# A change to a kernel

A Trainium2 kernel in raw Bass. Each change is traced through the code before it is run; then its result is given, and at the end why.

## The inputs

The reference program's inputs, by name, type and shape:

~~~text
L0_attn_x: float32 [4, 512, 128]
L0_attn_Wq: float32 [128, 128]
L0_attn_bq: float32 [128]
L0_attn_Wk: float32 [128, 128]
L0_attn_bk: float32 [128]
L0_attn_Wv: float32 [128, 256]
L0_attn_bv: float32 [256]
L0_attn_Wg: float32 [128, 256]
L0_attn_bg: float32 [256]
L0_attn_Wo: float32 [256, 128]
L0_attn_bo: float32 [128]
L0_ffn_wqkv: float32 [2, 128, 1536]
L0_ffn_q_scale: float32 [2, 64]
L0_ffn_k_scale: float32 [2, 64]
L0_ffn_wo: float32 [2, 512, 128]
L0_ffn_ln_g: float32 [2, 128]
L0_ffn_ln_b: float32 [2, 128]
L0_ffn_w1: float32 [2, 128, 682]
L0_ffn_b1: float32 [2, 682]
L0_ffn_w2: float32 [2, 341, 128]
L0_ffn_b2: float32 [2, 128]
L1_attn_Wk: float32 [128, 128]
L1_attn_Wq: float32 [128, 128]
L1_attn_Wv: float32 [128, 128]
L1_attn_Wo: float32 [128, 128]
L1_attn_bo: float32 [128]
L1_attn_kln_g: float32 [8]
L1_attn_kln_b: float32 [8]
L1_attn_qln_g: float32 [8]
L1_attn_qln_b: float32 [8]
L1_ffn_w1_w: float32 [512, 128]
L1_ffn_w1_s: float32 [512]
L1_ffn_w2_w: float32 [512, 128]
L1_ffn_w2_s: float32 [512]
L1_ffn_h1_w: float32 [512, 512]
L1_ffn_h1_s: float32 [512]
L1_ffn_h2_w: float32 [512, 512]
L1_ffn_h2_s: float32 [512]
L1_ffn_w3_w: float32 [128, 512]
L1_ffn_w3_s: float32 [128]
~~~

## The kernel

This version passes the check below. Parts that the changes do not touch are left out, as marked.

~~~python
from contextlib import ExitStack
import concourse.bass as bass
from concourse import mybir
ALU = mybir.AluOpType
ACT = mybir.ActivationFunctionType
F32 = mybir.dt.float32
F32R = mybir.dt.float32r
I32 = mybir.dt.int32
BF16 = mybir.dt.bfloat16
AX = mybir.AxisListType.X
P = 128
S = 512
NT = 4
G = 8
D = 128
H1, K1, V1 = 16, 8, 16
H2, D2, WIN = 8, 64, 64
# ... lines 18 to 22 left out
    at, out = 0, {}
# ... lines 24 to 34 left out
ROWS, ROWS_WIDTH = offsets(
    [("bvg1", 512), ("bo1", D), ("b2_0", D), ("b2_1", D), ("bo3", D), ("s3", D),
     ("g3", 256), ("b3", 256), ("qs0", 256), ("qs1", 256)])
CONSTS, CONSTS_WIDTH = offsets(
    [("ident", 128), ("rot1", 4 * S), ("headmask", H1), ("statemask", H1 * (V1 + 1)), ("chunkdecay", 1),
# ... lines 40 to 45 left out
def build(nc, x, wts, rows, consts, out):
    with ExitStack() as ctx:
# ... lines 48 to 56 left out
        hT = sb("x_features", [P, 2, S + 1])
# ... lines 58 to 65 left out
        qS = sb("q_strips", [P, 2, S], F32R)
        qS2 = sb("q_strips_shifted", [P, 2, S], F32R)
        kS = sb("k_strips", [P, 3, S], F32R)
# ... lines 69 to 74 left out
        def carve(sizes):
            offs, end = offsets(sizes)
            assert end <= ARENA, end
            return {k: arena[:, a:a + w] for k, (a, w) in offs.items()}
# ... lines 79 to 85 left out
            a, n = CONSTS[name]
            return C[:, a:a + n]
        ident = c_("ident")
        VW = H1 * (V1 + 1)
        a1 = carve([("qT", 2 * S), ("kT", 2 * S), ("scaled", 4 * S), ("v", G * VW), ("gate", G * 256),
                    ("kM", 2 * S), ("state", 2 * VW), ("statetmp", VW), ("on", 256), ("cen", 512), ("sq", 256),
                    ("cg", 512), ("y", 512), ("yT", 512), ("z", 256), ("den", 16), ("mu", 16), ("gvar", 32),
                    ("grstd", 32), ("qx", 2048), ("PT", 2 * 2048)])
        qT1 = a1["qT"].rearrange("p (b s) -> p b s", b=2)
        kT1 = a1["kT"].rearrange("p (b s) -> p b s", b=2)
        scaled1 = a1["scaled"].rearrange("p (k s) -> p k s", k=4)
        v1 = a1["v"].rearrange("p (g h d) -> p g h d", g=G, h=H1)
        gate1 = a1["gate"].rearrange("p (g d) -> p g d", g=G)
        kM1 = a1["kM"].rearrange("p (g d) -> p g d", g=G)
        state = a1["state"].rearrange("p (b d) -> p b d", b=2)
        cen1 = a1["cen"].rearrange("p (i h d) -> p i h d", i=2, h=H1)
        on1 = a1["on"].rearrange("p (h d) -> p h d", h=H1)
        sq1 = a1["sq"].rearrange("p (h d) -> p h d", h=H1)
        cg1 = a1["cg"].rearrange("p (i h d) -> p i h d", i=2, h=H1)
        y1 = a1["y"].rearrange("p (i d) -> p i d", i=2)
        yT1 = a1["yT"].rearrange("p (i d) -> p i d", i=2)
        z1 = a1["z"].rearrange("p (i d) -> p i d", i=2)
        gvar1 = a1["gvar"].rearrange("p (i d) -> p i d", i=2)
        grstd1 = a1["grstd"].rearrange("p (i d) -> p i d", i=2)
# ... lines 110 to 119 stand in the diff
        swapped2 = a2["qk"][:, 3072:4096]
        gel2 = a2["qk"][:, 0:1024].rearrange("p (i d) -> p i d", i=2)
        hh2 = a2["qk"][:, 1024:4096].rearrange("p (b k s) -> p b k s", b=2, k=3)
        qT2 = a2["qT"].rearrange("p (i m d) -> p i m d", i=2, m=4)
        sm2 = a2["sm"].rearrange("p (i h j) -> p i h j", i=2, h=H2)
        PT2 = a2["PT"].rearrange("p (i h j) -> p i h j", i=2, h=H2)
        vA2 = a2["vA"].rearrange("p (i h d) -> p i h d", i=4, h=H2)
        vS2 = a2["vS"].rearrange("p (i h d) -> p i h d", i=4, h=H2)
        o2 = a2["o"].rearrange("p (i h d) -> p i h d", i=2, h=H2)
        oT2 = a2["oT"].rearrange("p (i m d) -> p i m d", i=2, m=4)
        hn2 = a2["hn"].rearrange("p (i d) -> p i d", i=2)
        ss2 = a2["ss"].rearrange("p (i d) -> p i d", i=2)
        rn2 = a2["rn"].rearrange("p (i d) -> p i d", i=2)
        a3 = carve([("QS", G * S), ("PT0", 4 * S), ("PT1", 4 * S), ("PT2", 2 * S), ("KS", G * S), ("vp", G * S),
                    ("oS", 512), ("oN", G * D), ("cen", 1024), ("sq", 512), ("z", 256), ("ss", 32), ("t", 128),
                    ("rs", 128), ("mx", 32), ("r", 16)])
        PT3 = [a3[n].rearrange("p (h d) -> p h d", h=4) for n in ("PT0", "PT1", "PT2")]
        QS = a3["QS"].rearrange("p (g h r) -> p g h r", g=G, h=H3)
        KS = a3["KS"].rearrange("p (g h r) -> p g h r", g=G, h=H3)
        vp = a3["vp"].rearrange("p (g h r) -> p g h r", g=G, h=H3)
        oS3 = a3["oS"]
        oN3 = a3["oN"].rearrange("p (g h d) -> p g h d", g=G, h=H3)
        cen3 = a3["cen"].rearrange("p (i h d) -> p i h d", i=NT, h=32)
        sq3 = a3["sq"].rearrange("p (i h d) -> p i h d", i=2, h=32)
# ... lines 144 to 148 left out
        a4 = carve([("h0", 2 * 4 * S), ("h1", 2 * 4 * S), ("silu", 1024), ("z", 256), ("t", 256)])
# ... lines 150 to 154 left out
        banks = ctx.enter_context(nc.psum_tensor("bank", [P, 8 * 512], F32))
# ... lines 156 to 163 left out
        masks_loaded = sem("masks_loaded")
        masks_ready = sem("masks_ready")
        arrived = sem("arrived")
        go = sem("go")
        settle = sem("settle")
        cleared = []
        def counter(name):
            s = sem(name)
            cleared.append(s)
            return s
        retention_done = counter("retention_done")
        x_next = counter("x_next")
        stored = counter("stored")
        tables_ready = counter("tables_ready")
        dve_step = counter("dve_step")
        pool_step = counter("pool_step")
        pe_xT, xT_ready = counter("pe_xT"), counter("xT_ready")
        var_ready, rstd_ready = counter("var_ready"), counter("rstd_ready")
        xM_ready = counter("xM_ready")
        (pe_qk1, qk1_scaled, qkT_ready, pe_vg, gate_pre, gate_ready, pe_kM, kM_ready, ones_ready, xb1_ready,
         qx_ready, pe_sc, PT1_ready, pe_o1, pe_kv, state_ready, on_ready, cen_ready, gvar_ready, grstd_ready,
         cg_ready, y_ready, pe_yT, yT_ready, pe_wo1, z1_ready) = (counter(n) for n in (
             "pe_qk1", "qk1_scaled", "qkT_ready", "pe_vg", "gate_pre", "gate_ready", "pe_kM", "kM_ready",
             "ones_ready", "xb1_ready", "qx_ready", "pe_sc", "PT1_ready", "pe_o1", "pe_kv", "state_ready",
# ... lines 188 to 198 stand in the diff
        vS_landed = [counter(f"vS_landed{i}") for i in range(4)]
        (strips_blank, centred3, pe_qkv3, cen3_ready, sq3_ready, ss3_read, v3_ready, scaled3, affine3, affine_step,
         strips_ready, pe_qS, pe_kS, qS_ready, kS_ready, pe_A, mx_ready, negmax_ready, pe_qS2, qS2_ready,
         pe_B, E_ready, pe_V, oS_ready, pe_oS, oN_ready, pe_oN, oNT_ready, pe_wo3, z3_ready) = (counter(n) for n in (
             "strips_blank", "centred3", "pe_qkv3", "cen3_ready", "sq3_ready", "ss3_read", "v3_ready", "scaled3",
             "affine3", "affine_step", "strips_ready", "pe_qS", "pe_kS", "qS_ready", "kS_ready", "pe_A", "mx_ready",
             "negmax_ready", "pe_qS2", "qS2_ready", "pe_B", "E_ready", "pe_V", "oS_ready", "pe_oS", "oN_ready",
             "pe_oN", "oNT_ready", "pe_wo3", "z3_ready"))
        xb3_ready = counter("xb3_ready")
        hi_placed = counter("hi_placed")
        kept3 = counter("kept3")
        (pe_f1, pe_f2, silu_ready, h0_ready, pe_h1, h1_ready, pe_h2, h2_ready, pe_w3, z4_scaled, out_ready) = (
            counter(n) for n in ("pe_f1", "pe_f2", "silu_ready", "h0_ready", "pe_h1", "h1_ready", "pe_h2",
                                 "h2_ready", "pe_w3", "z4_scaled", "out_ready"))
        place = {}
        last = [None] * 8
        turn = [0]
        def take(pe, key, until, bank=None):
            if bank is None:
                bank = turn[0] % 7
                turn[0] += 1
            for s, v in last[bank] or []:
                pe.wait_ge(s, v)
            last[bank] = until
            place[key] = bank
            return psum[bank]
        def held(key):
            return psum[place[key]]
# ... lines 227 to 273 left out
        def tile(t):
            return slice(1 + t * P, 1 + (t + 1) * P)
        block = ctx.enter_context(nc.Block())
        @block.tensor
        def _(pe):
            def transposes(bank, sources, n=None):
                for i, src in enumerate(sources):
                    mm = pe.transpose(bank[:, i * P:(i + 1) * P], src, ident)
                return mm
            def features(c, b, ready, count):
                bank = take(pe, ("xT", c), [(xT_ready, c + 1)])
                pe.wait_ge(ready, count)
                transposes(bank, [xM[:, 4 * b + t, :] for t in range(NT)]).then_inc(pe_xT, 1)
            def retention():
                for b in range(2):
                    features(b, b, x_first[b], 16)
                for b in range(2):
                    pe.wait_ge(loaded[0], 16)
                    pe.wait_ge(xT_ready, b + 1)
                    for kind in range(4):
                        i = 4 * b + kind
                        bank = take(pe, ("qk1", i), [(qk1_scaled, i + 1)])
                        pe.matmul(bank[:], w_("qk1")[:, kind * P:(kind + 1) * P], hT[:, b, 1:S + 1],
                                  start=True, stop=True).then_inc(pe_qk1, 1)
                    for t in range(NT):
                        g = 4 * b + t
                        bank = take(pe, ("vg", g), [(gate_pre, g + 1)])
                        pe.matmul(bank[:], hT[:, b, tile(t)], w_("vg1"), start=True, stop=True).then_inc(pe_vg, 1)
                for b in range(2):
                    pe.wait_ge(qkT_ready, 2 * b + 2)
                    bank = take(pe, ("kM", b), [(kM_ready, b + 1)])
                    transposes(bank, [kT1[:, b, t * P:(t + 1) * P] for t in range(NT)]).then_inc(pe_kM, 1)
                def scores(g):
                    b, t = divmod(g, NT)
                    for c in range(4):
                        pe.wait_ge(qx_ready, 4 * g + c + 1)
                        bank = take(pe, ("sc", g, c), [(PT1_ready, 4 * g + c + 1)])
                        pe.matmul(bank[:], kT1[:, b, t * P:(t + 1) * P], qx1[g % 2][:, 4 * c:4 * c + 4, :],
                                  start=True, stop=True).then_inc(pe_sc, 1)
                def outputs(g):
                    b, t = divmod(g, NT)
                    bank = take(pe, ("o1", g), [(on_ready, g + 1)], bank=7)
# ... lines 316 to 321 left out
                    for h in range(H1):
                        if h % 4 == 0:
                            pe.wait_ge(PT1_ready, 4 * g + h // 4 + 1)
                        mm = pe.matmul(bank[:, 17 * h:17 * h + 17], PT1[:, g % 2, h, :], v1[:, g, h, :],
                                       start=(t == 0 and h == 0), stop=(h == H1 - 1), skip_group_check=True)
                    mm.then_inc(pe_o1, 1)
                    if t < NT - 1:
                        bank = take(pe, ("kv", g), [(state_ready, 3 * b + t + 1)])
# ... lines 330 to 333 left out
                def project(g):
                    pe.wait_ge(loaded[1], 16)
                    pe.wait_ge(y_ready, g + 1)
                    bank = take(pe, ("yT", g), [(yT_ready, g + 1)])
                    transposes(bank, [y1[:, g % 2, 0:P], y1[:, g % 2, P:2 * P]]).then_inc(pe_yT, 1)
                    bank = take(pe, ("wo1", g), [(z1_ready, g + 1)])
                    pe.wait_ge(yT_ready, g + 1)
                    for k in range(2):
                        mm = pe.matmul(bank[:, 0:P], yT1[:, g % 2, k * P:(k + 1) * P],
                                       w_("wo1")[:, k * P:(k + 1) * P], start=(k == 0), stop=(k == 1))
                    mm.then_inc(pe_wo1, 1)
                for s in range(G + 3):
                    if s < G:
                        scores(s)
# ... lines 348 to 351 left out
            def window_layer(l):
                src = xM if l == 0 else xi
                for s in range(G + 5):
                    g = s
                    if g < G:
                        n = G * l + g
                        b, t = divmod(g, NT)
                        if t == 0:
                            i = 4 * l + b
                            bank = take(pe, ("hT", i), [(hT_ready, i + 1)])
                            if l == 0:
                                pe.wait_ge(xM_ready, NT * (b + 1))
                            else:
                                pe.wait_ge(xf_ready, NT * (b + 1))
                            transposes(bank, [src[:, 4 * b + j, :] for j in range(NT)]).then_inc(pe_hT, 1)
                            pe.wait_ge(hT_ready, i + 1)
                        for j, (name, done, until) in enumerate((("q", pe_q, (swapped_ready, 2 * n + 1)),
                                                                 ("k", pe_k, (swapped_ready, 2 * n + 2)),
                                                                 ("v", pe_v, (vA_ready, n + 1)))):
                            bank = take(pe, (name, n), [until])
                            pe.matmul(bank[:], hT[:, b, t * P:(t + 1) * P], w_(f"qkv2_{l}")[:, 512 * j:512 * j + 512],
                                      start=True, stop=True).then_inc(done, 1)
                    g = s - 4
                    if 0 <= g < G:
                        n = G * l + g
                        pe.wait_ge(xa_ready, n + 1)
                        bank = take(pe, ("hs", n), [(hs_kept, n + 1)])
                        mm = pe.matmul(bank[:, 0:64], c_("shift"), xi[:, g, 64:P], start=True, stop=(g % NT == 0))
                        if g % NT:
                            mm = pe.matmul(bank[:, 0:64], c_("carry"), xi[:, g - 1, 64:P], start=False, stop=True)
                        mm.then_inc(pe_hs, 1)
                    g = s - 1
                    if 0 <= g < G:
                        n = G * l + g
# ... lines 386 to 392 stand in the diff
                    if 0 <= g < G:
                        n = G * l + g
                        pe.wait_ge(P_ready, n + 1)
                        for c in range(2):
                            bank = take(pe, ("PT", n, c), [(PT2_ready, 2 * n + c + 1)])
                            transposes(bank, [sm2[:, g % 2, 4 * c + i, :] for i in range(4)]).then_inc(pe_PT, 1)
                    g = s - 1
# ... lines 400 to 406 stand in the diff
                            pe.matmul(bank[:].rearrange("p (h j) -> p h j", h=4), ident_bf[:],
                                      band_bf[:, first:first + 1, :].to_broadcast([P, 4, P]),
# ... lines 409 to 418 stand in the diff
                    if 0 <= g < G:
                        n = G * l + g
                        pe.wait_ge(o_ready, 2 * n + 2)
                        bank = take(pe, ("oT", n), [(oT_ready, n + 1)])
                        transposes(bank, [o2[:, g % 2, 2 * i:2 * i + 2, :].rearrange("p h d -> p (h d)")
                                          for i in range(4)]).then_inc(pe_oT, 1)
                    g = s - 2
                    if 0 <= g < G:
                        n = G * l + g
                        pe.wait_ge(vA_ready, n + 1)
                        pe.wait_ge(vS_landed[n % 4], vS_count[n])
                        for c in range(2):
                            pe.wait_ge(PT2_ready, 2 * n + c + 1)
                            bank = take(pe, ("O", n, c), [(o_ready, 2 * n + c + 1)])
                            for i in range(4):
                                h = 4 * c + i
                                for w, v in ((0, vS2), (1, vA2)):
                                    mm = pe.matmul(bank[64 * w:64 * w + 64, 65 * i:65 * i + 65],
                                                   PT2[:, g % 2, h, 64 * w:64 * w + 64], v[:, n % 4, h, :],
                                                   start=True, stop=True)
                            mm.then_inc(pe_O, 1)
                    g = s - 3
                    if 0 <= g < G:
                        n = G * l + g
                        bank = take(pe, ("wo2", n), [(xa_ready, n + 1)])
                        pe.wait_ge(oT_ready, n + 1)
                        for k in range(4):
                            mm = pe.matmul(bank[:, 0:P], oT2[:, g % 2, k, :],
                                           w_(f"wo2_{l}")[:, k * P:(k + 1) * P], start=(k == 0), stop=(k == 3))
                        mm.then_inc(pe_wo2, 1)
# ... lines 449 to 452 left out
            def gelu_layer(l):
                for kb in range(3):
                    widen(l, 1, kb)
                for g in range(G):
# ... lines 457 to 460 left out
                    bank = take(pe, ("w2", n), [(xf_ready, n + 1)])
                    for kb, K in enumerate(KB):
                        mm = pe.matmul(bank[:, 0:P], hh2[0:K, b, kb, t * P:(t + 1) * P],
                                       w_(f"w2_{l}")[0:K, kb * P:(kb + 1) * P], start=(kb == 0), stop=(kb == 2))
                    mm.then_inc(pe_w2, 1)
            def widen(l, b, kb):
                i, K = 3 * (2 * l + b) + kb, KB[kb]
                pe.wait_ge(hT_ready, 4 * l + 2 + b + 1)
                for name, at, done, until in (("wg", HID, pe_wg, gel_ready), ("wa", 0, pe_wa, hh_ready)):
                    bank = take(pe, (name, i), [(until, i + 1)])
                    pe.matmul(bank[0:K, :], w_(f"w1_{l}")[:, at + kb * P:at + kb * P + K],
                              hT[:, b, 1:S + 1], start=True, stop=True).then_inc(done, 1)
            def normed(l, g):
# ... lines 474 to 476 left out
                if t == 0:
                    take(pe, ("hT", i), [(hT_ready, i + 1)], bank=7)
                pe.wait_ge(hn_ready, n + 1)
                mm = pe.transpose(held(("hT", i))[:, t * P:(t + 1) * P], hn2[:, g % 2, :], ident)
                mm.then_inc(pe_hT, 1)
            def causal():
                filled = [0]
                def project(g, bank):
                    b, t = divmod(g, NT)
                    bank = take(pe, ("qkv3", g), [(v3_ready, g + 1)], bank=bank)
                    pe.matmul(bank[:, 0:384], hT[:, b, tile(t)], w_("qkv3"), start=True, stop=True)\
                        .then_inc(pe_qkv3, 1)
                def features3(b):
                    bank = take(pe, ("xT", 2 + b), [(xT_ready, 2 + b + 1)], bank=6)
                    pe.wait_ge(xM_ready, G + NT * (b + 1))
                    transposes(bank, [xM[:, 4 * b + t, :] for t in range(NT)]).then_inc(pe_xT, 1)
                def strip_sources(src, u):
                    b, quad = divmod(u, 4)
                    return [src[:, 4 * b + t, 4 * quad:4 * quad + 4, :].rearrange("p h r -> p (h r)")
                            for t in range(NT)]
                def q_strips(u):
                    pe.wait_ge(strips_ready, NT * (u // 4 + 1))
                    bank = take(pe, ("qS", u), [(qS_ready, u + 1)], bank=6)
                    transposes(bank, strip_sources(QS, u)).then_inc(pe_qS, 1)
                def k_strips(u):
                    bank = take(pe, ("kS", u), [(kS_ready, u + 1)], bank=6)
                    transposes(bank, strip_sources(KS, u)).then_inc(pe_kS, 1)
                def shifted_strips(u):
                    pe.wait_ge(negmax_ready, u + 1)
                    bank = take(pe, ("qS2", u), [(qS2_ready, u + 1)], bank=6)
                    transposes(bank, strip_sources(QS, u)).then_inc(pe_qS2, 1)
                def next_pair(key, until):
                    i = filled[0] % 3
                    filled[0] += 1
                    for n in range(2):
                        take(pe, (key, n), until, bank=2 * i + n)
# ... lines 513 to 517 left out
                def first_pass(fills):
                    for f in fills:
# ... lines 520 to 524 left out
                        for n in range(2):
                            rows = slice(64 * p + 32 * n, 64 * p + 32 * n + 32)
                            for t, at in A_GROUPS[group]:
                                pe.matmul(psum[2 * i + n][:, at:at + (t + 1) * P], qS[rows, u % 2, t * P:(t + 1) * P],
                                          kS[rows, u % 3, 0:(t + 1) * P], start=(at == 0), stop=False,
                                          skip_group_check=True)
                    for f in fills:
                        u, group, p = fill_of(f)
                        for n in range(2):
                            for t, at in A_GROUPS[group]:
                                mm = masked(psum[2 * place["A", f] + n], at + t * P)
                        mm.then_inc(pe_A, 1)
                def second_pass(fills):
                    for f in fills:
# ... lines 539 to 542 left out
                        for n in range(2):
                            rows = slice(64 * p + 32 * n, 64 * p + 32 * n + 32)
                            for t, at in B_GROUPS[group]:
                                mm = pe.matmul(psum[2 * i + n][:, at:at + (NT - t) * P],
                                               kS[rows, u % 3, t * P:(t + 1) * P], qS2[rows, u % 2, t * P:S],
                                               start=(at == 0), stop=True, skip_group_check=True)
                        mm.then_inc(pe_B, 1)
                def values(u, group):
                    b, quad = divmod(u, 4)
                    if group == 0:
                        take(pe, ("o3", u), [(oS_ready, u + 1)], bank=7)
                        pe.wait_ge(v3_ready, NT * (b + 1))
                    pe.wait_ge(kept3, NF * u + 2 * group + 2)
                    for t, at in B_GROUPS[group]:
                        for h in range(4):
                            mm = pe.matmul(psum[7][32 * h:32 * h + 32, t * P:S], vp[:, 4 * b + t, 4 * quad + h, :],
                                           PT3[group][:, h, at:at + (NT - t) * P],
                                           start=(t == 0), stop=(t == 2), skip_group_check=True)
                    mm.then_inc(pe_V, 1)
                def head_outputs(u):
                    bank = take(pe, ("oS", u), [(oN_ready, u + 1)], bank=6)
                    pe.wait_ge(oS_ready, u + 1)
                    transposes(bank, [oS3[:, t * P:(t + 1) * P] for t in range(NT)]).then_inc(pe_oS, 1)
                def gather(b):
                    pe.wait_ge(oN_ready, 4 * (b + 1))
                    bank = take(pe, ("oN", b), [(oNT_ready, b + 1)], bank=6)
                    transposes(bank, [oN3[:, 4 * b + t, :, :].rearrange("p h d -> p (h d)") for t in range(NT)])\
                        .then_inc(pe_oN, 1)
                def finish(g, bank):
                    b, t = divmod(g, NT)
                    pe.wait_ge(oNT_ready, b + 1)
                    bank = take(pe, ("wo3", g), [(z3_ready, g + 1)], bank=bank)
# ... lines 575 to 607 left out
            def mlp():
                for b in range(2):
                    features(4 + b, b, xM_ready, 2 * G + NT * (b + 1))
                for b in range(2):
                    pe.wait_ge(xT_ready, 4 + b + 1)
                    for k in range(4):
                        i = 4 * b + k
                        for name, done, until in (("f1", pe_f1, silu_ready), ("f2", pe_f2, h0_ready)):
                            bank = take(pe, (name, i), [(until, i + 1)])
                            pe.matmul(bank[:], w_(name)[:, k * P:(k + 1) * P], hT[:, b, 1:S + 1],
                                      start=True, stop=True).then_inc(done, 1)
                def wide(name, src, have, done, until, b, ks):
                    pe.wait_ge(have, 4 * (b + 1))
                    for k in ks:
                        i = 4 * b + k
                        bank = take(pe, (name, i), [(until, i + 1)])
                        for c in range(4):
                            mm = pe.matmul(bank[:], w_(name)[:, 512 * c + k * P:512 * c + (k + 1) * P],
                                           src[:, b, c, :], start=(c == 0), stop=(c == 3))
                        mm.then_inc(done, 1)
                def narrow(b):
                    pe.wait_ge(h2_ready, 4 * (b + 1))
                    for t in range(NT):
                        g = NT * b + t
                        bank = take(pe, ("w3", g), [(z4_scaled, g + 1)])
                        for c in range(4):
                            mm = pe.matmul(bank[:, 0:P], h04[:, b, c, t * P:(t + 1) * P],
                                           w_("w3")[:, c * P:(c + 1) * P], start=(c == 0), stop=(c == 3))
                        mm.then_inc(pe_w3, 1)
# ... lines 637 to 662 left out
        def _(dve):
            steps = [0]
            def link(ins):
                steps[0] += 1
                ins.then_inc(dve_step, 1)
# ... lines 668 to 674 left out
            def norm_apply(k, dst, src):
                dve.wait_ge(rstd_ready, k + 1)
                return dve.tensor_scalar(dst, src, meanvar[:, k % 4, 0:1], rstd[:, k % 4:k % 4 + 1],
                                         ALU.subtract, ALU.mult)
            def retention():
# ... lines 680 to 683 left out
                for b in range(2):
                    for kind in range(4):
# ... lines 686 to 689 left out
                        dve.scalar_tensor_tensor(out=scaled1[:, kind, :], in0=held(("qk1", i))[:],
                                                 scalar=w_("bqk1")[:, kind:kind + 1],
                                                 in1=c_("rot1")[:, kind * S:(kind + 1) * S],
# ... lines 693 to 779 left out
            def tables():
# ... lines 781 to 785 left out
                first, last = ROWS["g3"][0], ROWS["b3"][0] + 256
                dve.tensor_scalar(gb3[:], R[:, first:last], float(D) ** -0.25, None, ALU.mult)
                rot2 = c_("rot2").rearrange("p (k t d) -> p k t d", k=4, t=NT)
                for l in range(2):
                    gains = r_(f"qs{l}").rearrange("p (k d) -> p k d", k=4)
                    for k in range(4):
                        ins = dve.tensor_tensor(table2[:, l, k % 2, :, k // 2, :], rot2[:, k, :, :],
                                                gains[:, k:k + 1, :].to_broadcast([P, NT, D2]), ALU.mult)
                ins.then_inc(tables_ready, 1)
# ... lines 795 to 801 left out
            def window_layer(l):
                src = xM if l == 0 else xi
# ... lines 804 to 807 left out
                first = LN2 + G * l
                def shifted_stats(g):
# ... lines 810 to 816 left out
                    norm_stats(first + g, [xi[:, g, 0:64], hn2[:, g % 2, 64:P]])
                def shifted_normed(g):
                    norm_apply(first + g, hn2[:, g % 2, 0:64], xi[:, g, 0:64])
                    norm_apply(first + g, hn2[:, g % 2, 64:P], hn2[:, g % 2, 64:P]).then_inc(hn_ready, 1)
                for s in range(G + 5):
                    g = s
                    if g < G:
# ... lines 824 to 830 left out
                        if n:
                            dve.wait_ge(qn_ready, n)
                        for i, name in enumerate("qk"):
                            raw = held((name, n))[:].rearrange("p (h d) -> p h d", h=H2)
                            plain = straight2[:, 512 * i:512 * i + 512].rearrange("p (h d) -> p h d", h=H2)
                            swap = swapped2[:, 512 * i:512 * i + 512].rearrange("p (h d) -> p h d", h=H2)
                            dve.tensor_tensor(plain, raw, table2[:, l, 0, t, i:i + 1, :].to_broadcast([P, H2, D2]),
                                              ALU.mult)
                            dve.tensor_tensor(swap[:, :, 0:32], raw[:, :, 32:64],
                                              table2[:, l, 1, t, i:i + 1, 0:32].to_broadcast([P, H2, 32]), ALU.mult)
                            dve.tensor_tensor(swap[:, :, 32:64], raw[:, :, 0:32],
                                              table2[:, l, 1, t, i:i + 1, 32:64].to_broadcast([P, H2, 32]),
                                              ALU.mult).then_inc(swapped_ready, 1)
                        if g in FIRST_TILES:
                            dve.wait_ge(swapped_ready, 2 * n + 2)
                            dve.tensor_tensor(straight2, straight2, swapped2, ALU.add).then_inc(rot_ready, 1)
                    if s >= 5:
                        shifted_normed(s - 5)
                    if 4 <= s < G + 4:
                        shifted_stats(s - 4)
                    g = s - 1
                    if 0 <= g < G:
                        n = G * l + g
                        if n >= 2:
                            dve.wait_ge(pe_PT, 2 * (n - 1))
                        for c in range(2):
                            dve.wait_ge(pe_S, 2 * n + c + 1)
                            scores = held(("S", n, c))[:].rearrange("p (h j) -> p h j", h=4)
                            mx = a2["mx"][:, 4 * c:4 * c + 4]
                            link(dve.tensor_reduce(mx, scores, AX, ALU.max))
                            dve.tensor_tensor(sm2[:, g % 2, 4 * c:4 * c + 4, :], scores,
                                              mx.unsqueeze(2).to_broadcast([P, 4, P]), ALU.subtract)\
                                .then_inc(smx_ready, 1)
                    g = s
                    if g < G:
                        n = G * l + g
                        if n >= 2:
                            dve.wait_ge(pe_kT, n - 1)
                        dve.wait_ge(rn_ready, n + 1)
                        dve.wait_ge(rot_ready, n + 1)
                        dve.tensor_tensor(qk2[:, g % 2, :].rearrange("p (h d) -> p h d", d=D2),
                                          straight2.rearrange("p (h d) -> p h d", d=D2),
                                          rn2[:, g % 2, :].unsqueeze(2).to_broadcast([P, 2 * H2, D2]), ALU.mult)\
                            .then_inc(qn_ready, 1)
                    g = s - 2
                    if 0 <= g < G:
                        n = G * l + g
                        if n >= 2:
                            dve.wait_ge(pe_oT, n - 1)
                        for c in range(2):
                            dve.wait_ge(pe_O, 2 * n + c + 1)
                            o = held(("O", n, c))[:, 0:260].rearrange("p (h d) -> p h d", h=4)
                            rs = a2["rs"][:, 4 * c:4 * c + 4].unsqueeze(2)
                            link(dve.reciprocal(rs, o[:, :, D2:D2 + 1]))
                            dve.tensor_tensor(o2[:, g % 2, 4 * c:4 * c + 4, :], o[:, :, 0:D2],
                                              rs.to_broadcast([P, 4, D2]), ALU.mult).then_inc(o_ready, 1)
                    g = s - 3
                    if 0 <= g < G:
                        n = G * l + g
                        dve.wait_ge(pe_wo2, n + 1)
                        dve.tensor_tensor(xi[:, g, :], held(("wo2", n))[:, 0:P], src[:, g, :], ALU.add)\
# ... lines 892 to 912 left out
            def centre_weights():
                qk = w_("qkv3")[:, 0:256].rearrange("p (h d) -> p h d", h=32)
                mean = a2["rn"].unsqueeze(2)
                link(dve.tensor_reduce(a2["rn"], qk, AX, ALU.add))
                link(dve.tensor_scalar(mean, mean, 1.0 / D3, None, ALU.mult))
                dve.tensor_tensor(qk, qk, mean.to_broadcast([P, 32, D3]), ALU.subtract).then_inc(centred3, 1)
            def causal():
# ... lines 920 to 925 left out
                def roots():
                    v, y = a3["z"][:, 0:128], a3["rs"]
                    half, t = a3["z"][:, 128:256], a3["t"]
# ... lines 929 to 931 left out
                    link(dve.tensor_scalar(half, v, -0.5, None, ALU.mult))
                    for _ in range(3):
                        link(dve.tensor_tensor(t, y, y, ALU.mult))
                        link(dve.tensor_tensor(t, t, half, ALU.mult))
                        link(dve.scalar_tensor_tensor(out=y, in0=t, scalar=1.5, in1=y, op0=ALU.add, op1=ALU.mult))
                def scale(g):
                    dve.wait_ge(cen3_ready, g + 1)
                    n, flat = cen3[:, g % NT], cen3[:, g % NT].rearrange("p h d -> p (h d)")
                    ins = dve.tensor_tensor(n, n, rs3[:, g % NT, :].unsqueeze(2).to_broadcast([P, 32, D3]), ALU.mult)
                    if g < NT:
                        link(ins)
                        link(dve.tensor_tensor(flat, flat, gb3[:, 0:256], ALU.mult))
                        dve.tensor_tensor(flat, flat, gb3[:, 256:512], ALU.add).then_inc(affine3, 1)
                    else:
                        ins.then_inc(scaled3, 1)
# ... lines 947 to 954 left out
                def maxima(f):
                    u, group, p = fill_of(f)
                    dve.wait_ge(pe_A, f + 1)
                    scores = pair_view(place["A", f])
                    for t, at in A_GROUPS[group]:
                        ins = dve.tensor_reduce(mx3[:, u % 2, t, 2 * p:2 * p + 2], scores[:, :, at:at + (t + 1) * P],
                                                AX, ALU.max)
                    ins.then_inc(mx_ready, 1)
# ... lines 963 to 1055 left out
        def _(act):
            def evac(dst, src):
                return act.activation(dst, src, ACT.Copy)
            def features(c, b):
                act.wait_ge(pe_xT, c + 1)
                evac(hT[:, b, 1:S + 1], held(("xT", c))[:]).then_inc(xT_ready, 1)
            def retention():
# ... lines 1063 to 1067 left out
                for b in range(2):
                    act.wait_ge(pe_kM, b + 1)
                    evac(kM1[:, 4 * b:4 * b + 4, :].rearrange("p g d -> p (g d)"), held(("kM", b))[:])\
                        .then_inc(kM_ready, 1)
                def expand(g):
# ... lines 1073 to 1075 left out
                    for h in range(H1):
                        if h % 4 == 0 and g >= 2:
                            act.wait_ge(pe_sc, 4 * (g - 2) + h // 4 + 1)
                        ins = act.activation(qx1[g % 2][:, h, :], qT1[:, b, t * P:(t + 1) * P], ACT.Copy,
                                             scale=c_("headmask")[:, h:h + 1])
                        if h % 4 == 3:
                            ins.then_inc(qx_ready, 1)
                expand(0)
                expand(1)
                for s in range(G + 3):
                    if s >= 3:
# ... lines 1087 to 1090 left out
                        evac(yT1[:, g % 2, :], held(("yT", g))[:, 0:256]).then_inc(yT_ready, 1)
                    if s + 2 < G:
                        expand(s + 2)
            def window_layer(l):
                for s in range(G + 3):
                    if s == G + 1:
                        normed_features(l, 0)
                    g = s
                    if g < G:
                        n = G * l + g
                        b, t = divmod(g, NT)
                        if t == 0:
                            i = 4 * l + b
                            act.wait_ge(pe_hT, (2 + G) * l + b + 1)
                            evac(hT[0:64, b, 0:S], held(("hT", i))[0:64, :])
                            evac(hT[64:P, b, 1:S + 1], held(("hT", i))[64:P, :]).then_inc(hT_ready, 1)
                        if n:
                            act.wait_ge(ss_ready, n)
                        for j, (name, done) in enumerate((("q", pe_q), ("k", pe_k))):
                            act.wait_ge(done, n + 1)
                            act.activation(sq2[:, 512 * j:512 * j + 512], held((name, n))[:], ACT.Square)\
                                .then_inc(sq_ready, 1)
                    g = s - 1
                    if 0 <= g < G:
                        n = G * l + g
                        if n >= 2:
                            act.wait_ge(pe_S, 2 * (n - 1))
                        act.wait_ge(pe_qT, n + 1)
                        evac(qT2[:, g % 2].rearrange("p m d -> p (m d)"), held(("qT", n))[:]).then_inc(qT_ready, 1)
                        act.wait_ge(pe_kT, n + 1)
# ... lines 1121 to 1132 stand in the diff
                        if n >= 2:
                            act.wait_ge(pe_O, 2 * (n - 1))
                        for c in range(2):
                            act.wait_ge(pe_PT, 2 * n + c + 1)
                            evac(PT2[:, g % 2, 4 * c:4 * c + 4, :].rearrange("p h j -> p (h j)"),
                                 held(("PT", n, c))[:]).then_inc(PT2_ready, 1)
                    g = s
                    if g < G:
                        n = G * l + g
                        act.wait_ge(pe_v, n + 1)
                        if n >= 4:
                            act.wait_ge(pe_O, 2 * (n - 2))
                        evac(vA2[:, n % 4, :, 0:D2], held(("v", n))[:].rearrange("p (h d) -> p h d", h=H2))\
                            .then_inc(vA_ready, 1)
                    g = s - 3
                    if 0 <= g < G:
                        n = G * l + g
                        act.wait_ge(pe_oT, n + 1)
                        if n >= 2:
                            act.wait_ge(pe_wo2, n - 1)
                        evac(oT2[:, g % 2].rearrange("p m d -> p (m d)"), held(("oT", n))[:]).then_inc(oT_ready, 1)
                    g = s - 1
                    if 0 <= g < G:
                        n = G * l + g
                        act.wait_ge(smx_ready, 2 * n + 2)
                        act.activation(sm2[:, g % 2], sm2[:, g % 2], ACT.Exp).then_inc(P_ready, 1)
            def normed_features(l, b):
                i = 4 * l + 2 + b
                act.wait_ge(pe_hT, (2 + G) * l + 2 + NT * (b + 1))
                act.activation(hT[:, b, 1:S + 1], held(("hT", i))[:], ACT.Identity,
# ... lines 1163 to 1174 left out
            def causal():
                def projected(g):
# ... lines 1177 to 1180 left out
                    evac(cen3[:, g % NT].rearrange("p h d -> p (h d)"), bank[:, 0:256]).then_inc(cen3_ready, 1)
# ... lines 1182 to 1185 left out
                    evac(vp[:, g, :, 0:D3], bank[:, 256:384].rearrange("p (h d) -> p h d", h=H3))\
                        .then_inc(v3_ready, 1)
                def place_high(g):
                    act.wait_ge(affine3, g + 1)
                    n = cen3[:, g % NT]
                    evac(QS[:, g, :, 0:8].bitcast(F32R), n[:, 0:16, :])
                    evac(QS[:, g, :, 8:16].bitcast(F32R), n[:, 0:16, :])
                    evac(KS[:, g, :, 0:8].bitcast(F32R), n[:, 16:32, :])
                    evac(KS[:, g, :, 16:24].bitcast(F32R), n[:, 16:32, :]).then_inc(hi_placed, 1)
                def gather(b):
                    act.wait_ge(pe_oN, b + 1)
                    evac(hT[:, b, 1:S + 1], held(("oN", b))[:]).then_inc(oNT_ready, 1)
                def q_strips(u):
# ... lines 1199 to 1201 left out
                    evac(qS[:, u % 2, :], held(("qS", u))[:]).then_inc(qS_ready, 1)
                def k_strips(u):
# ... lines 1204 to 1206 left out
                    evac(kS[:, u % 3, :], held(("kS", u))[:]).then_inc(kS_ready, 1)
                def shifted_strips(u):
# ... lines 1209 to 1211 left out
                    evac(qS2[:, u % 2, :], held(("qS2", u))[:]).then_inc(qS2_ready, 1)
# ... lines 1213 to 1220 left out
                def head_outputs(u):
# ... lines 1222 to 1224 left out
                    evac(oS3, psum[7][:]).then_inc(oS_ready, 1)
# ... lines 1226 to 1285 left out
        def _(pool):
# ... lines 1287 to 1315 left out
            def window_layer(l):
                for s in range(G + 4):
                    g = s
                    if g < G:
# ... lines 1320 to 1323 left out
                        if g not in FIRST_TILES:
                            pool.wait_ge(swapped_ready, 2 * n + 2)
                            if n:
                                pool.wait_ge(rot_ready, n)
                            pool.tensor_tensor(straight2, straight2, swapped2, ALU.add).then_inc(rot_ready, 1)
                    if s >= 4:
                        root(LN2 + G * l + s - 4)
            def gelu_layer(l):
# ... lines 1332 to 1334 left out
                ins = pool.tensor_tensor(xi[:], xi[:], r_(f"b2_{l}").unsqueeze(1).to_broadcast([P, G, D]), ALU.add)
                if l == 0:
                    ins.then_inc(xb2_ready, 1)
                else:
                    ins.then_inc(pool_step, 1)
# ... lines 1340 to 1349 left out
            def causal():
# ... lines 1351 to 1356 left out
                    pool.tensor_tensor(flat, flat, gb3[:, 0:256], ALU.mult).then_inc(affine_step, 1)
                    pool.wait_ge(affine_step, g - NT + 1)
                    pool.tensor_tensor(flat, flat, gb3[:, 256:512], ALU.add).then_inc(affine3, 1)
                def keep(f):
                    u, group, p = fill_of(f)
                    pool.wait_ge(E_ready, f + 1)
                    for t, at in B_GROUPS[group]:
                        diagonal = PT3[group][:, 2 * p:2 * p + 2, at:at + P]
                        ins = pool.affine_select(out=diagonal, in_=diagonal, pattern=[[0, 2], [1, P]],
                                                 compare_op=ALU.is_ge, fill=0.0, base=0, channel_multiplier=-1)
                    ins.then_inc(kept3, 1)
                for s in range(END):
                    for g in SCALE_AT.get(s, ()):
                        affine(g)
                    for f in fills_b(s):
                        keep(f)
                    if s in FINISHED_AT:
                        root(LN3 + FINISHED_AT[s])
                for g in range(NT, G):
                    root(LN3 + g)
            pool.wait_ge(masks_loaded, 16)
            pool.tensor_copy(later_bf[:],
                             arena[:, STAGING:STAGING + MASKS_WIDTH]).then_inc(masks_ready, 1)
            pool.wait_ge(zeros_ready, 1)
            pool.wait_ge(rows_loaded[0], 16)
# ... lines 1382 to 1388 stand in the diff
                pool.memset(vA2[:, :, :, D2:D2 + 1], 1.0)
                pool.drain().then_inc(pads_ready, 1)
                for l in range(2):
                    window_layer(l)
                    gelu_layer(l)
                causal()
                for g in range(G):
                    root(LN4 + g)
                pair_end(pool, it)
        @block.sync
        def _(sp):
            sp.dma_start(C[:, 0:CONST_CUTS[1]], consts[:, 0:CONST_CUTS[1]]).then_inc(consts_loaded[0], 16)
            for b in range(2):
                sp.dma_start(xM[:, 4 * b:4 * b + 4, :], x[b].rearrange("(t p) d -> p t d", p=P)).then_inc(x_first[b], 16)
            sp.dma_start(arena[:, STAGING:STAGING + MASKS_WIDTH], consts[:, CONSTS_WIDTH:]).then_inc(masks_loaded, 16)
            sp.dma_start(R[:, 0:ROW_CUTS[1]], rows[:, 0:ROW_CUTS[1]].to_broadcast([P, ROW_CUTS[1]]))\
                .then_inc(rows_loaded[0], 16)
            sp.dma_start(W[:, WEIGHT_CUTS[1]:WEIGHT_CUTS[2]], wts[:, WEIGHT_CUTS[1]:WEIGHT_CUTS[2]]).then_inc(loaded[1], 16)
            sp.wait_ge(x_first[1], 16)
            sp.wait_ge(loaded[0], 16)
            sp.wait_ge(consts_loaded[1], 16)
            sp.dma_start(C[:, CONST_CUTS[2]:CONST_CUTS[3]], consts[:, CONST_CUTS[2]:CONST_CUTS[3]])\
                .then_inc(consts_loaded[2], 16)
            sp.dma_start(R[:, ROW_CUTS[1]:], rows[:, ROW_CUTS[1]:].to_broadcast([P, ROWS_WIDTH - ROW_CUTS[1]]))\
# ... lines 1413 to 1416 left out
            with sp.Fori(0, 2) as it:
                sp.wait_ge(pads_ready, 1)
                for l in range(2):
                    for g in range(G):
                        n = G * l + g
                        sp.wait_ge(vA_ready, n + 1)
# ... lines 1423 to 1444 left out
def _layout(inp):
# ... lines 1446 to 1484 left out
    rows = np.ascontiguousarray(np.concatenate([r[n] for n in ROWS])[None, :])
    i = np.arange(P)
    pos = np.arange(S)
# ... lines 1488 to 1498 left out
    c["rot1"] = np.concatenate([(d[:, None, :] * m[None, :, :]).reshape(D, S)
# ... lines 1500 to 1507 left out
    half = np.arange(0, D2, 2, dtype=f32)
    inv = (1.0 / 10000.0 ** (half / f32(D2))).astype(f32)
    fr = (pos[:, None].astype(f32) * inv[None, :]).astype(f32).astype(np.float64)
    fr = np.concatenate([fr, fr], 1)
    base = (half + 0.4 * D2) / (1.4 * D2)
    scale = base[None, :].astype(np.float64) ** ((pos - S // 2) / float(WIN // 2))[:, None]
# ... lines 1514 to 1525 left out
    return {"x": np.ascontiguousarray(f["L0_attn_x"]), "wts": wts, "rows": rows, "consts": consts}
# ... lines 1527 to 1536 left out
~~~

## The check

Each version is built for the chip and then run in the instruction-level simulator with its race detector on. The run must end, and the outputs must be finite and agree with the reference within bounds. A version can fail by a data race, a semaphore race, a deadlock, NaN or inf, wrong values, a read of memory that it has not written, or a refusal by the build. The simulator fills memory that was never written with NaN and refuses most reads of bytes that still belong to an earlier tile.

## Change 1, to the kernel above

~~~diff
--- before.py
+++ after.py
@@ -110,10 +110,10 @@
         qx1 = [a1[n].rearrange("p (h d) -> p h d", h=H1) for n in ("qx", "scaled")]
         PT1 = a1["PT"].rearrange("p (i h d) -> p i h d", i=2, h=H1)
         VA = H2 * (D2 + 1)
-        a2 = carve([("kz", 2 * H2 * 192), ("sq", 1024), ("qk", 4096), ("qT", 2 * S), ("sm", 2 * 1024),
+        a2 = carve([("kk", 2 * 4 * 192), ("sq", 1024), ("qk", 4096), ("qT", 2 * S), ("sm", 2 * 1024),
                     ("PT", 2 * 1024), ("vA", 4 * VA), ("vS", 4 * VA), ("o", 1024), ("oT", 1024), ("hn", 256),
                     ("ss", 32), ("rn", 32), ("mx", 8), ("rs", 8)])
-        kz = a2["kz"].rearrange("p (i h j) -> p i h j", i=2, h=H2)
+        kk2 = a2["kk"].rearrange("p (i m j) -> p i m j", i=2, m=4)
         sq2 = a2["sq"]
         qk2 = a2["qk"][:, 0:2048].rearrange("p (i d) -> p i d", i=2)
         straight2 = a2["qk"][:, 2048:3072]
@@ -188,11 +188,11 @@
              "on_ready", "cen_ready", "gvar_ready", "grstd_ready", "cg_ready", "y_ready", "pe_yT", "yT_ready",
              "pe_wo1", "z1_ready"))
         (pads_ready, pe_hT, hT_ready, pe_q, pe_k, pe_v, sq_ready, ss_ready, rn_ready, qn_ready, swapped_ready,
-         rot_ready, pe_qT, pe_kT, qT_ready, kz_ready, vA_ready, pe_S, smx_ready, P_ready, pe_PT,
+         rot_ready, pe_qT, pe_kT, qT_ready, kk_ready, vA_ready, pe_S, smx_ready, P_ready, pe_PT,
          PT2_ready, pe_O, o_ready, pe_oT, oT_ready, pe_wo2, xa_ready, pe_hs, hs_kept, hn_ready, pe_wg, pe_wa, gel_ready,
          hh_ready, xb2_ready, pe_w2, xf_ready) = (counter(n) for n in (
              "pads_ready", "pe_hT", "hT_ready", "pe_q", "pe_k", "pe_v", "sq_ready", "ss_ready", "rn_ready",
-             "qn_ready", "swapped_ready", "rot_ready", "pe_qT", "pe_kT", "qT_ready", "kz_ready", "vA_ready",
+             "qn_ready", "swapped_ready", "rot_ready", "pe_qT", "pe_kT", "qT_ready", "kk_ready", "vA_ready",
              "pe_S", "smx_ready", "P_ready", "pe_PT", "PT2_ready", "pe_O", "o_ready", "pe_oT",
              "oT_ready", "pe_wo2", "xa_ready", "pe_hs", "hs_kept", "hn_ready", "pe_wg", "pe_wa", "gel_ready", "hh_ready",
              "xb2_ready", "pe_w2", "xf_ready"))
@@ -386,7 +386,7 @@
                         pe.wait_ge(qn_ready, n + 1)
                         bank = take(pe, ("qT", n), [(qT_ready, n + 1)])
                         transposes(bank, [qk2[:, g % 2, i * P:(i + 1) * P] for i in range(4)]).then_inc(pe_qT, 1)
-                        bank = take(pe, ("kT", n), [(kz_ready, n + 1)])
+                        bank = take(pe, ("kT", n), [(kk_ready, n + 1)])
                         transposes(bank, [qk2[:, g % 2, 512 + i * P:512 + (i + 1) * P] for i in range(4)])\
                             .then_inc(pe_kT, 1)
                     g = s - 2
@@ -400,7 +400,7 @@
                     if 0 <= g < G:
                         n = G * l + g
                         pe.wait_ge(qT_ready, n + 1)
-                        pe.wait_ge(kz_ready, n + 1)
+                        pe.wait_ge(kk_ready, n + 1)
                         for c in range(2):
                             bank = take(pe, ("S", n, c), [(smx_ready, 2 * n + c + 1)])
                             first = 0 if g % NT == 0 else 1
@@ -409,10 +409,11 @@
                                       start=True, stop=False, skip_group_check=True)
                             for i in range(4):
                                 h = 4 * c + i
+                                rows = slice(64 * (h % 2), 64 * (h % 2) + 64)
                                 for w in range(2):
                                     mm = pe.matmul(bank[64 * w:64 * w + 64, i * P:(i + 1) * P],
-                                                   qT2[:, g % 2, h // 2, 64 * w:64 * w + 64],
-                                                   kz[:, g % 2, h, 64 * w:64 * w + P],
+                                                   qT2[rows, g % 2, h // 2, 64 * w:64 * w + 64],
+                                                   kk2[rows, g % 2, h // 2, 64 * w:64 * w + P],
                                                    start=False, stop=True, skip_group_check=True)
                             mm.then_inc(pe_S, 1)
                     g = s - 3
@@ -1121,12 +1122,10 @@
                         src = held(("kT", n))[:].rearrange("p (m d) -> p m d", m=4)
                         if n:
                             act.wait_ge(pe_S, 2 * n)
-                        for half in range(2):
-                            rows = slice(64 * half, 64 * half + 64)
-                            ins = evac(kz[rows, g % 2, half:H2:2, 64:192], src[rows, :, :])
-                            if g % NT < NT - 1:
-                                ins = evac(kz[rows, (g + 1) % 2, half:H2:2, 0:64], src[rows, :, 64:P])
-                        ins.then_inc(kz_ready, 1)
+                        ins = evac(kk2[:, g % 2, :, 64:192], src)
+                        if g % NT < NT - 1:
+                            ins = evac(kk2[:, (g + 1) % 2, :, 0:64], src[:, :, 64:P])
+                        ins.then_inc(kk_ready, 1)
                     g = s - 2
                     if 0 <= g < G:
                         n = G * l + g
@@ -1382,7 +1381,7 @@
             with pool.Fori(0, 2) as it:
                 retention()
                 retention_end(pool)
-                pool.memset(kz[:], 0.0)
+                pool.memset(kk2[:, 0, :, 0:64], 0.0)
                 pool.memset(vS2[:], 0.0)
                 pool.drain().then_inc(settle, 1)
                 pool.memset(vS2[:, :, :, D2:D2 + 1], 1.0)
~~~

### Trace

1. The diff, in order.
   - The a2 carve: `("kz", 2 * H2 * 192)` becomes `("kk", 2 * 4 * 192)`. The view `kk2` is [i=2, m=4, j=192], and every later a2 name moves down.
   - Counter `kz_ready` is renamed `kk_ready`, in the tuple and in the string list.
   - The PE `take` for ("kT", n) is released by `kk_ready`.
   - The PE score step waits on `kk_ready`, and both operands of its score matmuls are cut to `rows`, 64 partitions by parity of h.
   - Two or four half-partition evacuations become one or two full ones into `kk2`.
   - Pool: `memset(kz[:])` becomes `memset(kk2[:, 0, :, 0:64])`.

2. Rename. The position of `kk_ready` matches in both lists, between `qT_ready` and `vA_ready`. The printed users are the kT `take`, the score wait and the ACT increment. There is one increment per n, as before, so waits for n+1 are met. No count changes.

3. ACT writes.
   - For g=0: `evac(kk2[:, 0, :, 64:192], src)` and then `kk2[:, 1, :, 0:64]` from `src[:, :, 64:P]`; the shapes are [128,4,128] and [128,4,64].
   - For g=1: slot 1 columns 64:192, and slot 0 columns 0:64.
   - For g=3: only slot 1 columns 64:192, because 3 % 4 is not below 3. For g=7 the same.
   - Is a slot overwritten while the scores still read it? `act.wait_ge(pe_S, 2 * n)` means both banks of tile n-1 are finished. Slot (g+1)%2 was last read by tile n-1 and slot g%2 by tile n-2. Closed by that wait.
   - `kk_ready` rides on the last evacuation, and ScalarE is strict FIFO.

4. Bytes read before written. The scores of g read `kk2[rows, g%2, h//2, 0:128]` and `64:192`.
   - g=0 reads slot 0 columns 0:64, which the Pool memset fills and `pool.drain()` follows.
   - g=1 reads slot 1 columns 0:64, which g=0 wrote.
   - g=4 reads slot 0 columns 0:64, which still hold g=1's keys. Is that garbage? It is finite. The old code also held g=1's keys there, as nothing wrote zeros in the loop. The mask matmul takes `first = 0` for g % NT == 0.
   - Layer 1's g=0 finds g=5's copy, finite too.
   - No NaN arises from the smaller memset.

5. Arithmetic. Old: K=128 with the other head's 64 rows zero. New: K=64 over `rows`. For h=3, rows are 64:128 and h//2 = 1, which is where the transposed pair puts the odd head in both qT2 and kk2. The sums are equal. The operands start at partition 0 or 64 and both agree; outputs start at 0 or 64 with M=64. The form is legal.

6. Which part of the PE array does each matmul use? Take c=0 and one bank, say bank X.
   - Mask matmul: K=128, writes all 512 columns on 128 partitions, `start=True`.
   - h=0, w=0: rows 0-63, output partitions 0-63, columns 0:128. h=0, w=1: rows 0-63, output partitions 64-127.
   - h=1, w=0: rows 64-127, output partitions 0-63, columns 128:256. h=1, w=1: rows 64-127, partitions 64-127.
   - h=2 returns to rows 0-63, and h=3 to rows 64-127.
   So heads 0 and 1 occupy different row tiles, while both write bank X in the same quadrants 0 and 1 (w=0) and 2 and 3 (w=1).

7. Does anything keep h=0 and h=1 apart?
   - The lines between them are consecutive `pe.matmul` calls with no wait and no semaphore. The sole increment, `mm.then_inc(pe_S, 1)`, follows all eight.
   - The Trainium skill's page "TensorE: Matmul & The Clock Gate" states that matmuls on distinct row groups run concurrently in the array, starting about 4 ns apart.
   - Its page "PSUM — Partial Sum Buffer" states that different row tiles may not access one PSUM bank at once, that software must synchronise them, and that the measured result in one bank × quadrant is a PSUM collision. Disjoint columns do not help.
   - In-order starting and ending does not separate writes that overlap in time.
   The suspicion stands: h=0 against h=1 in bank X, and equally h=1 against h=2.

8. Do existing row-tiled matmuls already do the same? In `first_pass`, rows `64 * p + 32 * n` go to `psum[2 * i + n]`: n=0 and n=1 write separate banks, and each fill holds its own pair from `next_pair`. Within a fill, each row tile thus has a bank to itself. The O step uses full K=128 with only column tiles differing. The old score step used K=128 for every head. The new loop is the one printed place where two row tiles of one tiling mode share a bank with nothing ordering them.

9. The moved a2 names, against a3.
   - kk ends at 1536 instead of 3072; `qk` moves from 4096..8192 to 2560..6656. `hh2` is then 3584..6656 and `gel2` 2560..3584.
   - a3's `QS` is 0..4096, `PT0` 4096..6144, `KS` 9216..13312.
   - Formerly `QS` covered just kz and sq, which the GELU phase does not use; now it overlaps `gel2` and 512 columns of `hh2`.
   - Is QS written before the last GELU matmuls end? A `strips_blank` counter exists, but its writer is in lines left out, so this remains a possible second race.
   The carve shrinks, so the `ARENA` assert is safe.

10. Weighing. Names, counts, coverage of `kk2` and arithmetic all hold. The fault that is certain on the printed lines is step 7: in the first score step, adjacent matmuls from row tiles 0 and 64 write one PSUM bank with nothing between them. It occurs at the first window tile. Step 9 could add a race on the arena, later in the run. The forecast is a report of an unordered PSUM bank conflict; the remaining doubt is whether the detector models row-tile concurrency.

Verdict before the run: it fails with a data race (chance of passing: 10 in 100).

### Result

The version failed with a data race.

~~~text
PsumBankConflict: PSUM bank conflict (core 0): PE WRITE(bank) and the earlier PE WRITE(bank) both use PSUM bank 6, partitions 0-31, and nothing orders them: the earlier instruction is PE instruction #256 and engine PE is only synchronized with PE instructions through #254. PSUM collision: two Tensor Engine matmuls from different row tiles (stationary operands at SBUF partitions 0 and 64, tiling mode 64x64) write the same PSUM bank quadrant (partitions 0-63 and 0-63) without ordering. The PE array runs different row tiles of one tiling mode concurrently; on trn2 this is NRT error 1004 (PSUM_COLLISION) at 4 or more fp32 columns per matmul and silently wrong sums at 1-2 columns.
Prior Instruction I-513 :  PE Matmult out=[dt.float32@bank_set+3072:[[4096, 64], [1, 128]]] in=[dt.float32@arena_set:[[21200, 64], [1, 128]], dt.float32@arena_set+6656:[[21200, 64], [1, 64]]] start_tensor_calc=False stop_tensor_calc=True tile_size=(64, 64) tile_position=(0, 0) 
Current Instruction I-515 :  PE Matmult out=[dt.float32@bank_set+3200:[[4096, 64], [1, 128]]] in=[dt.float32@arena_set+1356800:[[21200, 64], [1, 128]], dt.float32@arena_set+1363456:[[21200, 64], [1, 64]]] start_tensor_calc=False stop_tensor_calc=True tile_size=(64, 64) tile_position=(64, 0) 
~~~

## Trying a fix

Step 7 found it: I-513, stationary at partition 0, and I-515, at 64, are heads 0 and 1, both writing bank 6, with engine PE synchronized only through #254. A repair must keep one parity per bank. Step 9's likely arena race is mended too.

~~~diff
--- before.py
+++ after.py
@@ -111,5 +111,5 @@
         PT1 = a1["PT"].rearrange("p (i h d) -> p i h d", i=2, h=H1)
         VA = H2 * (D2 + 1)
-        a2 = carve([("kk", 2 * 4 * 192), ("sq", 1024), ("qk", 4096), ("qT", 2 * S), ("sm", 2 * 1024),
+        a2 = carve([("kk", 2 * 4 * 192), ("spare", 2 * 4 * 192), ("sq", 1024), ("qk", 4096), ("qT", 2 * S), ("sm", 2 * 1024),
                     ("PT", 2 * 1024), ("vA", 4 * VA), ("vS", 4 * VA), ("o", 1024), ("oT", 1024), ("hn", 256),
                     ("ss", 32), ("rn", 32), ("mx", 8), ("rs", 8)])
@@ -409,5 +409,5 @@
                                       start=True, stop=False, skip_group_check=True)
                             for i in range(4):
-                                h = 4 * c + i
+                                h = 2 * i + c
                                 rows = slice(64 * (h % 2), 64 * (h % 2) + 64)
                                 for w in range(2):
@@ -860,5 +860,5 @@
                             mx = a2["mx"][:, 4 * c:4 * c + 4]
                             link(dve.tensor_reduce(mx, scores, AX, ALU.max))
-                            dve.tensor_tensor(sm2[:, g % 2, 4 * c:4 * c + 4, :], scores,
+                            dve.tensor_tensor(sm2[:, g % 2, c:H2:2, :], scores,
                                               mx.unsqueeze(2).to_broadcast([P, 4, P]), ALU.subtract)\
                                 .then_inc(smx_ready, 1)
~~~

With `h = 2 * i + c`, each score bank sees one 64-row tile; the two banks of a tile differ. DVE's `c:H2:2` returns the heads to their order, and Exp waits for both halves, so counts hold. `spare` restores the old arena offsets, within the former total, so `QS` again misses `gel2` and `hh2`. The remaining risk is the ordering between the K=128 mask matmul and the 64-row matmuls, and any fault in left-out lines. Chance of passing: 87 in 100.

The patched version passed the check.

The run confirms that one row half per score bank, with `c:H2:2` restoring head order, cures the fault without an added wait; the patched version was not run on a chip. One parity per bank is not the only repair, as the "must" above has it: a wait that orders the two row tiles' writes would also meet the rule. The full-width copies and K=64 matmuls stay. `spare` gives up the 1536 columns the carve had saved. It rests on left-out lines and was not tested alone, so its need is unproven. The printed lines show no other place to mend.

## Why change 1 failed

The deciding rule is on the Trainium skill's page "PSUM — Partial Sum Buffer": matmuls of different row tiles of one tiling mode may not write one PSUM bank quadrant unordered. Before the change the score operands had K=128 for every head, so the score step had no two row tiles.

A chip would be harmed: the same page measured error 1004 at 4 or more fp32 columns per matmul, and these write 128.

The trace in hindsight. The forecast was right. Step 7 decided it, with step 6 supplying the bank, rows and partitions.

Step 10's doubt whether the detector models row-tile concurrency is settled: it does. Step 9's arena overlap follows from the printed carves, but whether it races rests on left-out lines, and the failing run stopped before reaching it. The patched version lacks that overlap: `("spare", 2 * 4 * 192)` brings `qk` back to 4096, the end of `QS`. Its pass therefore does not show whether the overlap would have raced.

To carry over. When a change cuts a matmul's contraction to part of the partitions, list each matmul's row tile and output bank. Two row tiles of one tiling mode with nothing ordering them must not write the same bank quadrant, even if their columns are disjoint; separate banks, or a wait between the writes, keep them apart.
